# A change to a kernel

A Trainium2 kernel in Tile. Each change is traced through the code before it is run; then its result is given, and at the end why.

## The inputs

From the reference program:

~~~python
kernel_name = 'mk_seq_postln_d1_jaxref_r4_88f30e'
~~~

The reference program's inputs, by name, type and shape:

~~~text
L0_attn_x: float32 [16, 512, 256]
L0_attn_qkv_w: float32 [768, 256]
L0_attn_proj_w: float32 [256, 256]
L0_attn_proj_b: float32 [256]
L0_attn_slopes: float32 [16]
L0_ffn_routing_W: float32 [8, 256]
L0_ffn_expert_bias: float32 [8]
L0_ffn_sW1: float32 [256, 128]
L0_ffn_sb1: float32 [128]
L0_ffn_sW2: float32 [128, 256]
L0_ffn_sb2: float32 [256]
L0_ffn_rW1: float32 [8, 256, 128]
L0_ffn_rb1: float32 [8, 128]
L0_ffn_rW2: float32 [8, 128, 256]
L0_ffn_rb2: float32 [8, 256]
~~~

## The kernel

This version passes the check below. Parts that the changes do not touch are left out, as marked.

~~~python
import math
from collections import deque
from contextlib import ExitStack
import numpy as np
import concourse.bass as bass
import concourse.tile as tile
from concourse import mybir
from concourse.bass import IndirectOffsetOnAxis, ds
from concourse._compat import with_exitstack
F32 = mybir.dt.float32
F32R = mybir.dt.float32r
BF16 = mybir.dt.bfloat16
I32 = mybir.dt.int32
AF = mybir.ActivationFunctionType
ALU = mybir.AluOpType
AX = mybir.AxisListType
PSUM = bass.MemoryType.PSUM
DRAM = bass.MemoryType.DRAM
SP = mybir.EngineType.SP
P = 128
N = 512
C = 256
H = 16
D = 16
E = 8
HID = 128
NT4 = 4
EPS = 1e-5
GROUPS = (6, 5, 3)
RING = 4
ROWS = 54
XW = C + 3
TINY = 2.0 ** -60
LAG = 28
AHEAD = 40
ENG = ("pe", "dve", "act", "pool", "sp", "dma")
DELAY = {"pe": 80, "dve": 270, "act": 290, "pool": 150, "sp": 0, "dma": 1050, None: 0}
AREG = 407
BUFS = {"ml": 1, "xt": 2, "Tsp": 2, "hl": 2, "A": 1, "x1": 1, "xs": 6, "x1c": 2, "row": 1}
SLABS = 25
CAP = {"P": 12, "OT": 2, "half": 1, "z": 3, "th": 2, "wt": 14, "xsT": 4, "ysb": 4}
SPARE = {"wt": 6, "xsT": 1, "half": 1}
SAME = {"pe": 0, "dve": 130, "act": 160, "pool": 110, "sp": 0, "dma": 0}
SPD = 475
BK = (3, 3, 3)
SWD = 1000
REG = 407
STRIDE = 0.8
PV = 4
LATE = (0, 0)
DENSE = 40
END = 100
PRE = 12
EAGER = {"s": 2, "m": 4, "e": 4, "p": 4, "o": 8}
def slot_tiles(batches):
    return (2 * N * batches - E) // P + E
def region(batches):
    return N * batches + P
def shape_constants():
    inv = np.float32(1.0) / np.power(np.float32(10000.0), np.arange(0, D, 2, dtype=np.float32) / np.float32(D)).astype(np.float32)
    fr = (np.arange(N, dtype=np.float32)[:, None] * inv[None, :].astype(np.float32)).astype(np.float32)
    sin, cos = np.sin(fr.astype(np.float64)), np.cos(fr.astype(np.float64))
    rope = np.repeat(np.stack([cos.T, sin.T], axis=1), P // 8, axis=0).astype(np.float32)
    pos = np.arange(N)
    qk = np.zeros((6, 2, N), np.float32)
    for t in range(3):
        qk[2 * t, 0] = pos // P > t
        qk[2 * t + 1, 0] = np.where(pos // P > t, -pos, 0)
        qk[2 * t, 1] = np.where(pos // P == t, pos, 0)
        qk[2 * t + 1, 1] = pos // P == t
    qk = np.concatenate([qk, np.ones((2, 2, N), np.float32)])
    half = np.repeat([[0.0, 1.0]], 27, axis=0).astype(np.float32)
    half[:18] = [1.0, 0.0]
    i = np.arange(P)
    sq = np.stack([np.eye(P), np.minimum(i[:, None] - i[None, :], 0), (i[:, None] < i[None, :]).astype(np.float64)],
                  axis=1).astype(np.float32)
    ramp = np.zeros((P, N + 3 * P), np.float32)
    ramp[:, 3 * P:4 * P] = np.minimum(i[None, :] - i[:, None], 0)
    nt = max(slot_tiles(g) for g in GROUPS)
    row = np.concatenate([E - np.arange(E), np.arange(nt)] + [np.arange(E) * region(g) for g in GROUPS])
    row = row.astype(np.float32)[None, :]
    col = np.arange(P, dtype=np.float32)[:, None]
    return {"c_rope": rope, "c_qk": qk, "c_sq": sq, "c_ramp": ramp, "c_row": row, "c_half": half, "c_col": col}
@with_exitstack
def tile_layer(ctx: ExitStack, tc: tile.TileContext, a: dict, out: bass.AP, groups=GROUPS):
    nc = tc.nc
    x = a["L0_attn_x"]
    NB = x.shape[0]
    assert sum(groups) < NB
    NK = 64 * NB
    NTM = max(slot_tiles(g) for g in groups)
    NR = E + NTM + E * len(groups)
    const = ctx.enter_context(tc.tile_pool(name="const", bufs=1))
    sb1p = ctx.enter_context(tc.tile_pool(name="sb1p", bufs=1))
    sb2p = ctx.enter_context(tc.tile_pool(name="sb2p", bufs=2))
    sbp = ctx.enter_context(tc.tile_pool(name="sbp", bufs=1))
    psp = ctx.enter_context(tc.tile_pool(name="psp", bufs=1, space=PSUM))
    dram = ctx.enter_context(tc.tile_pool(name="dram", bufs=2, space=DRAM))
    dram1 = ctx.enter_context(tc.tile_pool(name="dram1", bufs=1, space=DRAM))
    psO = psp.tile([P, N], F32, name="psOt")
    nc.vector.memset(psO, 0.0)
    banks = deque(psp.tile([P, N], F32, name=f"bank{i}") for i in range(7))
    def split(hi, lo, src):
        nc.scalar.copy(hi, src)
        nc.vector.tensor_sub(lo, src, hi.bitcast(F32))
    def keep(name, shape, dt=F32):
        return const.tile(shape, dt, name=name)
    ident, diag = keep("ident", [P, P]), keep("diag", [P, 2, P], BF16)
    tri, ones = keep("tri", [P, P], BF16), keep("ones", [P, P], BF16)
    ramp = keep("ramp", [P, N + 3 * P])
    rope = keep("rope", [P, 2, N])
    crow, ccol = keep("crow", [P, NR]), keep("ccol", [P, 1])
    ebb, pbb = keep("ebb", [P, E]), keep("pbb", [P, C])
    sb1c, sb1h = keep("sb1c", [P, 1]), keep("sb1h", [P, 1])
    sl, s8, st, rq, fs = (keep(n, [P, H]) for n in ("sl", "s8", "st", "rq", "fs"))
    rqx = keep("rqx", [P, 2, 4, 2])
    fx, one1, nfm = keep("fx", [1, 4, 2, 2, 4]), keep("one1", [1, 1]), keep("nfm", [16, 4])
    WTh, WTl = keep("WTh", [P, 2, 3 * C], F32R), keep("WTl", [P, 2, 3 * C], F32R)
    WPh, WPl = keep("WPh", [P, 2, C], F32R), keep("WPl", [P, 2, C], F32R)
    S1h, S1l = keep("S1h", [P, 2, HID], F32R), keep("S1l", [P, 2, HID], F32R)
    S2 = keep("S2", [P, C])
    rb1, rb1T, rb1Th = keep("rb1", [E, HID]), keep("rb1T", [P, E]), keep("rb1Th", [P, E])
    WR = keep("WR", [P, 2, 2 * E], F32R)
    B2, half = keep("B2", [27, C], F32R), keep("half", [27, 2])
    stk = [keep(f"stk{i}", [P, 3, 2, N], F32R) for i in range(RING)]
    V = [keep(f"V{i}", [P, NT4, H, D + 1]) for i in range(2)]
    zero = keep("zero", [P, XW])
    slabs = deque(keep(f"slab{i}", [P, N]) for i in range(SLABS))
    sreg = [nc.scalar.alloc_register(f"slope{h}") for h in range(H)]
    based = [dram1.tile([N, C], F32, name=f"based{b}") for b in range(sum(groups))]
    xs = [dram1.tile([E * region(max(groups[i::2], default=1)), XW], F32, name=f"xs{i}") for i in range(2)]
    ys = [dram1.tile([slot_tiles(max(groups[i::2], default=1)) * P, C], F32, name=f"ys{i}") for i in range(2)]
    clock, soon, place = [0.0], [0.0], [0]
    free_at = {e: 0.0 for e in ENG}
    tasks, returns = [], []
    room = {"any": 7, "bank": BK[0], "S": BK[1], "T": BK[2], "O": 1, "M": 2, "V": 2, "stk": RING, "ln": 2, "gate": 1, "sg": 2}
    room.update(BUFS, slab=SLABS, **CAP)
    def buf(tag, shape, name, dt=F32):
        return sbp.tile(shape, dt, tag=tag, name=name, bufs=BUFS[tag])
    def need(wait=0, when=None, dep=True, alt=None, **kw):
        use = [(e, kw.pop(e)) for e in list(kw) if e in ENG]
        if kw.get("bank") or kw.get("S") or kw.get("T"):
            kw["any"] = 1
        n = sum(v * (4 if k == "half" else 1) for k, v in kw.items() if k in CAP)
        spare = max([SPARE.get(k, 0) for k, v in kw.items() if k in CAP and v], default=0)
        if n:
            kw["slab"] = n
        return {"use": use, "wait": wait, "when": when, "held": kw, "dep": dep, "alt": alt, "spare": spare}
    def either(cost, **kw):
        return need(pool=2 * cost, alt=("dve", cost), **kw)
    def on(e):
        return {"pool": nc.gpsimd, "dve": nc.vector}[e]
    def dma(size, n=1, regs=0, **kw):
        return need(sp=n * SPD + regs * REG, dma=size / 360, **kw)
    class Task:
        def __init__(self, key, gen, deps, when):
            self.key, self.gen, self.deps, self.when = key, gen, deps, when
            self.want, self.ready, self.done, self.sent = None, soon[0], None, None
        def start(self):
            if self.want is None:
                if any(d.done is None for d in self.deps) or self.when and not self.when():
                    return False
                self.ready = max([self.ready, clock[0] if self.when else 0] + [d.done for d in self.deps])
                self.want = next(self.gen)
                self.ready += self.want["wait"]
            return True
        def engine(self):
            w = self.want
            if not w["use"]:
                return ""
            e = w["use"][0][0]
            if w["alt"] and (place[0] == 0 or place[0] > NK - END) and free_at[w["alt"][0]] <= clock[0]:
                return w["alt"][0]
            if free_at[e] <= clock[0]:
                return e
            if w["alt"] and free_at[w["alt"][0]] <= clock[0] and free_at[e] > clock[0] + w["alt"][1]:
                return w["alt"][0]
            return None
        def can(self):
            w = self.want
            if self.ready > clock[0] or any(room[r] < n + (w["spare"] if r == "slab" else 0) for r, n in w["held"].items()):
                return False
            return w["when"] is None or w["when"]()
        def step(self, e):
            w = self.want
            end, eng, first = clock[0], None, clock[0]
            use = [w["alt"]] if w["alt"] and e == w["alt"][0] else w["use"]
            for eng, cost in use:
                end = free_at[eng] = max(end, free_at[eng]) + cost
                if eng == e:
                    first = end
            for r, n in w["held"].items():
                room[r] -= n
            soon[0] = end + DELAY[eng]
            try:
                self.want = self.gen.send(e)
                u = self.want["use"]
                if not self.want["dep"]:
                    self.ready = first
                elif self.want["dep"] == "start":
                    self.ready = clock[0]
                elif u and u[0][0] == eng:
                    self.ready = end + SAME[eng]
                else:
                    self.ready = soon[0]
                self.ready += self.want["wait"]
            except StopIteration:
                self.done = soon[0]
                tasks.remove(self)
    def add(key, gen, deps=(), when=None):
        t = Task(key, gen, deps, when)
        tasks.append(t)
        return t
    def free(what, n=1):
        returns.append((soon[0], what, n, None))
    def give(bank, what="bank"):
        returns.append((soon[0], what, 1, ("any", banks, [bank])))
    def put(what, *tiles):
        returns.append((soon[0], what, 1, ("slab", slabs, tiles)))
    def done(ts):
        return all(t.done is not None and t.done <= clock[0] for t in ts)
    def run():
        while tasks:
            for r in [r for r in returns if r[0] <= clock[0]]:
                returns.remove(r)
                room[r[1]] += r[2]
                if r[3] is not None:
                    room[r[3][0]] += len(r[3][2])
                    r[3][1].extend(r[3][2])
            best = {}
            for t in tasks:
                if not t.start() or not t.can():
                    continue
                e = t.engine()
                if e is None:
                    continue
                if e not in best or t.key < best[e].key:
                    best[e] = t
            if best:
                soon[0] = clock[0]
                for e, t in best.items():
                    if t.can() and t.engine() == e:
                        t.step(e)
                continue
            later = [r[0] for r in returns] + [f for f in free_at.values()] + [t.ready for t in tasks if t.want is not None]
            later += [d.done for t in tasks if t.want is None for d in t.deps if d.done is not None]
            later = [v for v in later if v > clock[0]]
            assert later, [(t.gen.__name__, t.key, t.want) for t in tasks][:40]
            clock[0] = min(later)
    def one(key, fn, deps=(), **kw):
        def step():
            fn((yield need(**kw)))
        return add(key, step(), deps)
    def load(key, dst, src, size, deps=()):
        def step():
            yield dma(size)
            nc.sync.dma_start(dst, src)
            yield need()
        return add(key, step(), deps)
    def chain(key, *ops, deps=()):
        def step():
            for cost, fn in ops:
                yield need(dve=cost)
                fn()
        return add(key, step(), deps)
    tsv, tsc, stt = nc.vector.tensor_single_scalar, nc.vector.tensor_scalar, nc.vector.scalar_tensor_tensor
    def split(key, hi, lo, src, cost, deps=(), after=None):
        def step():
            yield need(act=cost)
            nc.scalar.copy(hi, src)
            e = yield either(cost)
            on(e).tensor_sub(lo, src, hi.bitcast(F32))
            if after:
                after()
        return add(key, step(), deps)
# ... lines 276 to 278 left out
    def raw_qk():
        yield dma(P * 2 * N * 4, xt=1)
        raw["qk"] = buf("xt", [P, 2, 2, C], "rawqk")
        nc.sync.dma_start(raw["qk"].rearrange("p c f o -> p c (f o)"), a["wT"][:, 0:2 * C].rearrange("(c p) o -> p c o", p=P))
        yield need()
    l_qk = add(-298, raw_qk())
    def spread(q4):
        tsc(fx[:, q4], fs[0:1, q4 * 4:q4 * 4 + 4].rearrange("p (j r) -> p r j", r=2).unsqueeze(3).to_broadcast([1, 2, 2, 4]),
            -1.0, None, op0=ALU.mult)
# ... lines 288 to 302 left out
    def signs():
        yield need(pe=300, bank=1)
        ps = banks.popleft()
        for q4 in range(4):
            nc.tensor.matmul(ps[:16, q4:q4 + 1], lhsT=fx[:, q4].rearrange("p r j t -> p (r j t)"), rhs=one1, start=True, stop=True)
        yield need(dve=70)
        nc.vector.tensor_copy(nfm, ps[:16, 0:4])
        give(ps)
# ... lines 311 to 313 left out
    def scale(f, c):
        v = raw["qk"][:, c, f].rearrange("p (d q k j) -> p d q k j", d=D, q=4, k=2)[:, :, :, 0]
        nc.vector.tensor_mul(v, v, rqx[:, f].unsqueeze(1).to_broadcast([P, D, 4, 2]))
# ... lines 317 to 319 left out
        def parts(f=f):
            o = slice(f * C, f * C + C)
            yield need(act=520)
            nc.scalar.copy(WTh[:, :, o], raw["qk"][:, :, f])
            yield need(dve=602)
            nc.vector.tensor_sub(WTl[:, :, o], raw["qk"][:, :, f], WTh[:, :, o].bitcast(F32))
            if f:
                free("xt")
# ... lines 328 to 330 left out
        def get():
            yield dma(P * N * 4, wt=1)
            slab = slabs.popleft()
            r["w"] = slab.rearrange("p (c o) -> p c o", c=2)[:, :, :hi.shape[2]]
            nc.sync.dma_start(r["w"], src.rearrange("(c p) o -> p c o", p=P))
            yield need()
            yield need(act=520)
            nc.scalar.copy(hi, r["w"])
            e = yield either(602)
            on(e).tensor_sub(lo, r["w"], hi.bitcast(F32))
            put("wt", slab)
# ... lines 342 to 346 left out
    def qkrows():
        yield dma(8 * 4096, x1c=1, Tsp=1)
        b_ = buf("x1c", [8, 2, N], "qkb")
        nc.sync.dma_start(b_, a["c_qk"])
        yield need(dve=1100)
        raw["r"] = buf("Tsp", [8, 2, 2, N], "qkr", F32R)
        nc.vector.tensor_copy(raw["r"], b_.unsqueeze(2).to_broadcast([8, 2, 2, N]))
        free("x1c")
    l_rows = add(-275, qkrows())
    c_stk = []
    def zeros(i, s):
        e = yield either(1000)
        on(e).memset(stk[i].bitcast(F32)[:, s], 0.0)
    def rows(i):
        v = stk[i].bitcast(F32)
        r = raw["r"].bitcast(F32)
        for par in range(2):
            yield need(sp=650, dma=140, dep=par == 0)
            nc.sync.dma_start(v[par * ROWS + 48:par * ROWS + ROWS, 0:2 + par:1 + par], r[0:6])
            yield need(sp=650, dma=30, dep=False)
            nc.sync.dma_start(v[2 * ROWS + 2 * par:2 * ROWS + 2 * par + 2, 1 + par], r[6:8, 0])
        yield need()
        if i == RING - 1:
            free("Tsp")
# ... lines 371 to 374 left out
    def squares():
        yield dma(P * 3 * P * 4, xt=1)
        q_ = buf("xt", [P, 3, P], "sq")
        nc.sync.dma_start(q_, a["c_sq"])
        yield need(dve=135)
        nc.vector.tensor_copy(ident, q_[:, 0])
        yield need(dve=202, dep=False)
        nc.vector.tensor_copy(diag, q_[:, 0:2])
        yield need(dve=135, dep=False)
        nc.vector.tensor_copy(tri, q_[:, 2])
        free("xt")
# ... lines 386 to 418 left out
    def front(b):
        s_ = {}
        due = 64 * b - LAG
        def load():
            yield dma(N * C * 4, xt=1)
            s_["x"] = buf("xt", [P, 2, N], f"x{b}")
            nc.sync.dma_start(s_["x"], a["xT"][b].rearrange("(c p) n -> p c n", p=P))
            yield need(Tsp=1)
            s_["xT"] = buf("Tsp", [P, 2, 2, N], f"xT{b}", F32R)
            s_["nx"], s_["nT"] = 2, 8
        def last(key, what):
            s_[key] -= 1
            if s_[key] == 0:
                free(what)
        def xT(c):
            hi, lo = s_["xT"][:, 0, c], s_["xT"][:, 1, c]
            yield need(act=520)
            nc.scalar.copy(hi, s_["x"][:, c])
            e = yield either(602)
            on(e).tensor_sub(lo, s_["x"][:, c], hi.bitcast(F32))
            last("nx", "xt")
# ... lines 440 to 452 left out
        def room_for(hf):
            yield need(half=1)
        def sine(hf, h):
            e = yield either(602)
            v = s_["v", hf, h] = slabs.popleft()
            on(e).tensor_mul(v, s_["u", hf, 1 - h], rope[:, 1])
        def turn(hf, h):
# ... lines 460 to 467 left out
            if hf not in s_:
                s_[hf] = dram.tile([2 * P, 2, N], F32, tag=f"hld{hf}", name=f"hld{b}_{hf}")
# ... lines 470 to 481 left out
        def va():
            yield need(V=1)
        def vv(t):
            yield need(pe=654, bank=1)
            ps = banks.popleft()
            for c in range(2):
                for i, (s, w) in enumerate(((0, WTh), (0, WTl), (1, WTh))):
                    nc.tensor.matmul(ps[:, :C], lhsT=s_["xT"][:, s, c, t * P:(t + 1) * P], rhs=w[:, c, 2 * C:],
                                     start=c == 0 and i == 0, stop=c == 1 and i == 2)
            last("nT", "Tsp")
            yield need(act=264)
            nc.scalar.copy(V[b % 2][:, t, :, 0:D], ps[:, :C].rearrange("p (h d) -> p h d", d=D))
            give(ps)
        def stack(hf, qd):
            g = 4 * b + 2 * hf + qd
            for par in range(2):
                yield dma(3 * 64 * N * 4, 3, stk=1 - par, dep=False)
                src = s_[hf].rearrange("p s n -> (p s n)").rearrange("(d a k m) -> d a k m", d=D, a=4, k=4)[:, qd * 2 + par]
                for r, sl_ in enumerate((slice(0, 3, 2), slice(0, 4, 3), slice(1, 3, 1))):
                    r0 = par * ROWS + r * 16
                    dst = stk[g % RING].bitcast(F32)[r0:r0 + 16, 0:2 + par:1 + par]
                    nc.sync.dma_start(dst.rearrange("p s j n -> p s (j n)"), src[:, sl_])
            yield need()
# ... lines 505 to 518 left out
    def s_parts(k):
        g, i = divmod(k, 16)
        return g, i, i // 8, (i // 2) % 4, i % 2
    def s_mm(k):
        g, i, jj, qt, par = s_parts(k)
        if i == 0:
            Mt[g] = sb2p.tile([P, 16], F32, tag="M", name=f"M{g}")
        ps = St[k] = banks.popleft()
        st_ = stk[g % RING]
        nc.tensor.matmul(ps, lhsT=st_[:2 * ROWS, 0, jj, qt * P:(qt + 1) * P], rhs=st_[:2 * ROWS, 1 + par, jj, :],
                         start=True, stop=True)
    def s_max(k):
        g, i, jj, qt, par = s_parts(k)
        col = par * 8 + jj * 4 + qt
        h = (g % 4) * 4 + jj * 2 + par
        ps = St.pop(k)
        give(ps, "S")
        nc.vector.tensor_tensor_reduce(ps, ps, ramp[:, (3 - qt) * P:(3 - qt) * P + N], fs[:, h:h + 1], -3.0e38,
                                       ALU.add, ALU.max, Mt[g][:, col:col + 1])
    def m_path(g):
# ... lines 539 to 550 left out
        md = dram.tile([2, 16, P], F32, tag="md", name=f"md{g}")
# ... lines 552 to 558 left out
    def t_parts(k):
        g, i = divmod(k, 16)
        return g, i, i // 8, (i // 4) % 2, i % 4
    def t_mm(k):
        g, i, qh, kp, hh = t_parts(k)
        jj, par = hh // 2, hh % 2
        ps = Tt[k] = banks.popleft()
        st_ = stk[g % RING]
        for kk in range(2):
            kt = kp * 2 + kk
            nc.tensor.matmul(ps[:, kk * 256:kk * 256 + 256], lhsT=st_[:2 * ROWS + 4, 1 + par, jj, kt * P:(kt + 1) * P],
                             rhs=st_[:2 * ROWS + 4, 0, jj, qh * 256:qh * 256 + 256], start=kk == 0, stop=kk == 1 and qh != kp)
    def t_diag(k):
        g, i, qh, kp, hh = t_parts(k)
        if qh == kp:
            nc.tensor.matmul(Tt[k].rearrange("p (a n) -> p a n", a=4)[:, 0::3], lhsT=diag[:, 0],
                             rhs=diag[:, 1].unsqueeze(1).to_broadcast([P, 2, P]), start=False, stop=True)
    def t_exp(k):
        g, i, qh, kp, hh = t_parts(k)
        pt = slabs.popleft()
        give(Tt[k], "T")
        nc.scalar.activation(pt, Tt.pop(k), AF.Exp, scale=sreg[(g % 4) * 4 + hh])
        pts.append(pt)
    def pv(k):
        g, i, qh, kp, hh = t_parts(k)
        pp = [pts.popleft() for hh in range(4)]
        for t in pp:
            put("P", t)
        for kk in range(2):
            for hh in range(4):
                nc.tensor.matmul(psO[32 * hh:32 * hh + D + 1, qh * 256:qh * 256 + 256],
                                 lhsT=V[g // 4 % 2][:, kp * 2 + kk, (g % 4) * 4 + hh, :], rhs=pp[hh][:, kk * 256:kk * 256 + 256],
                                 start=kp == 0 and kk == 0, stop=kp == 1 and kk == 1)
    def o_copy(k):
        g = k // 16
        b = g // 4
        OT[g] = slabs.popleft()
        nc.scalar.copy(OT[g], psO)
        if g % 4 == 0:
            AB[b] = {}
            AB[b]["alloc"] = add(16 * g, o_alloc(b))
        done_o[g] = add(16 * g + 20, o_part(g), [AB[b]["alloc"]])
        if g % 4 == 3:
            back(b)
    def o_alloc(b):
        yield need(A=1)
        AB[b]["A"] = buf("A", [P, NT4, C], f"A{b}")
    def o_part(g):
# ... lines 607 to 613 left out
        rc = sb2p.tile([P, NT4, 4], F32, tag="rc", name=f"rc{g}")
# ... lines 615 to 620 left out
    def rsqrt_guess(y, v):
        yield need(dve=73)
        nc.vector.tensor_single_scalar(y.bitcast(I32), v.bitcast(I32), 1, op=ALU.logical_shift_right)
        yield need(dve=73)
        nc.vector.tensor_scalar(y.bitcast(I32), y.bitcast(I32), -1.0, float(0x5F3759DF), op0=ALU.mult, op1=ALU.add)
    def tiny(fast, **kw):
        return need(**{"dve": 75} if fast else {"pool": 166}, **kw)
    def rsqrt(y, v, tmp, fast):
        eng = nc.vector if fast else nc.gpsimd
        for _ in range(3):
            yield tiny(fast)
            eng.tensor_mul(tmp, y, y)
            yield tiny(fast)
            eng.tensor_mul(tmp, tmp, v)
            yield tiny(fast)
            eng.tensor_scalar(tmp, tmp, -0.5, 1.5, op0=ALU.mult, op1=ALU.add)
            yield tiny(fast)
            eng.tensor_mul(y, y, tmp)
    def layernorm(dst, src, tag, first, fast):
        bs = []
        for t in range(NT4):
            yield need(dve=327, ln=int(t == 0), dep=t == 0)
            if t == 0:
                mv = sb2p.tile([P, NT4, 2], F32, tag="mv", name=f"mv{tag}")
            bs.append(sb2p.tile([P, 6], F32, tag="bs", name=f"bs{tag}_{t}", bufs=5))
# ... lines 646 to 649 left out
        ve = sb2p.tile([P, NT4], F32, tag="ve", name=f"ve{tag}")
        rs = sb2p.tile([P, NT4], F32, tag="rs", name=f"rs{tag}")
        tm = sb2p.tile([P, NT4], F32, tag="tm", name=f"tm{tag}")
# ... lines 653 to 681 left out
    GR = {}
    def group(gi):
        if gi not in GR:
            nt = groups[gi] * NT4
            GR[gi] = {"oh": [sb1p.tile([P, nt, E], F32, tag=f"g_oh{r}", name=f"oh{r}_{gi}") for r in range(2)],
                      "sf": sb1p.tile([P, 2, nt], F32, tag="g_sf", name=f"sf_{gi}"),
                      "cnt": sb1p.tile([P, E], F32, tag="g_cnt", name=f"cnt_{gi}", bufs=2),
                      "off": crow[:, E + NTM + gi * E:E + NTM + (gi + 1) * E],
                      "first": True, "scats": [], "tasks": []}
        return GR[gi]
    def back(b):
        s_ = {}
# ... lines 694 to 696 left out
        def xb():
            yield dma(N * C * 4, xt=1)
            s_["xb"] = buf("xt", [P, NT4, C], f"xb{b}")
            nc.sync.dma_start(s_["xb"], x[b].rearrange("(t p) c -> p t c", p=P))
            yield need(pool=2303)
            nc.gpsimd.tensor_add(s_["xb"], s_["xb"], pbb.unsqueeze(1).to_broadcast([P, NT4, C]))
        def alloc(dst, n):
            yield need(Tsp=1)
            s_[dst] = buf("Tsp", [P, 2, 2, N], f"{dst}{b}", F32R)
            s_["n" + dst] = n
        def last(key, what):
            s_[key] -= 1
            if s_[key] == 0:
                free(what)
# ... lines 711 to 741 left out
        def ln1():
            yield need(x1=1)
            s_["x1"] = buf("x1", [P, NT4, XW], f"x1_{b}")
            s_["nx1"] = 1 if b not in slotted else 2
            yield from layernorm(s_["x1"], s_["xb"], f"a{b}", True, b not in slotted)
        def router():
# ... lines 748 to 764 left out
            lg = s_["lg"] = sb2p.tile([P, NT4, E], F32, tag="lg", name=f"lg{b}")
# ... lines 766 to 771 left out
        def gt(shape, nm, dt=F32, bufs=1):
            return sb1p.tile(shape, dt, tag=f"t_{nm}", name=f"{nm}{b}", bufs=bufs)
        def b3(t):
            return t.unsqueeze(2).to_broadcast([P, NT4, E])
# ... lines 776 to 813 left out
            yield need(dve=119)
            nc.vector.reciprocal(z, z)
            yield need(dve=77)
            nc.vector.tensor_mul(z, z, e)
            yield need(dve=77)
            nc.vector.tensor_mul(q, z, z)
            yield need(dve=73)
            nc.vector.tensor_scalar(p, q, 1.0 / (17 * 4 ** 8), None, op0=ALU.mult)
            for k in range(7, 0, -1):
                yield need(dve=77)
                nc.vector.scalar_tensor_tensor(p, p, 1.0 / ((2 * k + 1) * 4 ** k), q, op0=ALU.add, op1=ALU.mult)
            yield need(dve=77)
            nc.vector.scalar_tensor_tensor(p, p, 1.0, z, op0=ALU.add, op1=ALU.mult)
            yield need(dve=77)
            nc.vector.scalar_tensor_tensor(p, m, 0.0, p, op0=ALU.max, op1=ALU.add)
            yield from rsqrt_guess(q, p)
            fast = b not in slotted or place[0] > NK - END
            eng = nc.vector if fast else nc.gpsimd
            yield from rsqrt(q, p, z, fast)
            g = gt([P, 2, NT4], "g")
            yield tiny(fast)
            eng.tensor_mul(g, q, p)
            if b in slotted:
                gh = gt([P, 2, NT4], "gh")
                x1 = s_["x1"]
                yield tiny(fast)
                eng.tensor_scalar(gh, g, 0.5, None, op0=ALU.mult)
                yield tiny(fast)
                eng.tensor_copy(x1[:, :, C], gh[:, 1])
                yield tiny(fast, dep=False)
                eng.tensor_sub(x1[:, :, C + 1], gh[:, 0], gh[:, 1])
                yield tiny(fast, dep=False)
                eng.tensor_copy(x1[:, :, C + 2], mm[:, 0])
            s_["gg"] = g
        def coef():
            g = s_["gg"]
            cf = s_["cf"] = gt([P, NT4, E], "cf")
            w = gt([P, NT4, E], "w")
            yield need(dve=204)
            nc.vector.tensor_mul(cf, s_["oh"][0], b3(g[:, 0]))
            nc.vector.tensor_mul(w, s_["oh"][1], b3(g[:, 1]))
            yield need(dve=102)
            nc.vector.tensor_add(cf, cf, w)
            cs = gt([P, NT4, 27], "cs", F32R)
            csf = cs.bitcast(F32)
            yield need(pool=900)
            nc.gpsimd.memset(csf[:, :, 8:9], 1.0)
            nc.gpsimd.memset(csf[:, :, 17:18], 0.0)
            nc.gpsimd.memset(csf[:, :, 26:27], 1.0)
            nc.gpsimd.tensor_copy(cs[:, :, 0:8], cf)
            nc.gpsimd.tensor_sub(cs[:, :, 9:17], cf, csf[:, :, 0:8])
            nc.gpsimd.tensor_copy(cs[:, :, 18:26], cf)
            yield need(pe=436, bank=1)
            ps = banks.popleft()
            for t in range(NT4):
                nc.tensor.transpose(ps[:27, t * P:(t + 1) * P], csf[:, t, :], ident)
            yield need(act=478, row=1)
            s_["cT"] = buf("row", [27, N], f"cT{b}", F32R)
            nc.scalar.copy(s_["cT"], ps[:27])
            give(ps)
            last("ngate", "gate")
        def slots():
            g = group(gi)
            oh = s_["oh"]
            A = gt([P, NT4, E], "A", BF16)
            yield need(dve=100)
            nc.vector.tensor_add(A, oh[0], oh[1])
            yield need(pe=60, bank=1)
            ps = banks.popleft()
            Af = A.rearrange("p t e -> p (t e)")
            for t in range(NT4):
                nc.tensor.matmul(ps[:, (t + 1) * E:(NT4 + 1) * E].rearrange("p (t e) -> p t e", e=E), lhsT=ones,
                                 rhs=A[:, t:t + 1].to_broadcast([P, NT4 - t, E]), start=t == 0, stop=False)
            nc.tensor.matmul(ps[:, E:NT4 * E], lhsT=tri, rhs=Af[:, E:], start=False, stop=False)
            nc.tensor.matmul(ps[:, :E], lhsT=tri, rhs=Af[:, :E], start=False, stop=True)
            base = gt([P, NT4, E], "base")
            w = gt([P, NT4, E], "w2")
            s_["idx"] = gt([P, 2, NT4], "idx", I32, 2)
            c0 = g["off"] if g["first"] else g["cnt"]
            g["first"] = False
            yield need(dve=180)
            nc.vector.tensor_add(base, ps[:, :NT4 * E].rearrange("p (t e) -> p t e", e=E), c0.unsqueeze(1).to_broadcast([P, NT4, E]))
            nc.vector.tensor_add(g["cnt"], ps[:, NT4 * E:(NT4 + 1) * E], c0)
            give(ps)
            for r in range(2):
                sf = g["sf"][:, r, bi * NT4:(bi + 1) * NT4]
                yield need(dve=102)
                nc.vector.tensor_mul(w, oh[r], base)
                yield need(dve=102)
                nc.vector.tensor_reduce(sf, w, axis=AX.X, op=ALU.add)
                yield need(dve=71)
                nc.vector.tensor_copy(s_["idx"][:, r], sf)
            last("ngate", "gate")
        def scat():
            g = group(gi)
            for r in range(2):
                for t in range(NT4):
                    yield need(pool=1080, dma=368, dep=False)
                    ins = nc.gpsimd.indirect_dma_start(out=xs[gi % 2][:, :],
                                                       out_offset=IndirectOffsetOnAxis(ap=s_["idx"][:, r, t:t + 1], axis=0),
                                                       in_=s_["x1"][:, t, :], in_offset=None)
                    scatter_order(ins, g["scats"])
            yield need(wait=SWD)
            last("nx1", "x1")
        def shared():
            for c in range(2):
                yield need(pe=648, bank=1 - c, z=1 - c)
                if c == 0:
                    ps = banks.popleft()
                for i, (w, s) in enumerate(((S1h, 0), (S1h, 1), (S1l, 0))):
                    nc.tensor.matmul(ps, lhsT=w[:, c, :], rhs=s_["x1T"][:, s, c, :], start=c == 0 and i == 0, stop=c == 1 and i == 2)
            last("nx1T", "Tsp")
            yield need(act=571)
            z = s_["z"] = slabs.popleft()
            nc.scalar.activation(z, ps, AF.Identity, bias=sb1c)
            yield need(act=571, th=1, dep=False)
            th = slabs.popleft()
            nc.scalar.activation(th, ps, AF.Tanh, scale=0.5, bias=sb1h)
            give(ps)
            yield need(dve=602)
            nc.vector.scalar_tensor_tensor(z, th, 1.0, z, op0=ALU.add, op1=ALU.mult)
            put("th", th)
            s_["nz"] = 2
        def base(hv):
            for tt in range(2):
                yield need(pe=536, bank=1 - tt)
                if tt == 0:
                    ps = banks.popleft()
                t = hv * 2 + tt
                o_ = ps[:, tt * C:(tt + 1) * C]
                nc.tensor.matmul(o_, lhsT=s_["z"][:, t * P:(t + 1) * P], rhs=S2, start=True, stop=False)
                nc.tensor.matmul(o_, lhsT=s_["cT"][:, t * P:(t + 1) * P], rhs=B2, start=False, stop=True)
            s_["nz"] -= 1
            if s_["nz"] == 0:
                put("z", s_["z"])
            s_["nr"] = s_.get("nr", 2)
            last("nr", "row")
            yield need(dve=602)
            nc.vector.tensor_add(s_["xb"][:, hv * 2:hv * 2 + 2], s_["x1"][:, hv * 2:hv * 2 + 2, 0:C],
                                 ps.rearrange("p (t c) -> p t c", t=2))
            give(ps)
            s_["nb"], s_["nq"] = s_.get("nb", 2), s_.get("nq", 2) - 1
            if s_["nq"] == 0:
                last("nx1", "x1")
            if b in slotted:
                yield dma(256 * C * 4)
                nc.sync.dma_start(based[b][hv * 256:hv * 256 + 256].rearrange("(t p) c -> p t c", p=P), s_["xb"][:, hv * 2:hv * 2 + 2])
                yield need()
                last("nb", "xt")
            else:
                s_["nb"] -= 1
        def dense_w(e):
            yield dma(P * N * 4, wt=1, hl=1)
            w = s_["w", e] = slabs.popleft()
            nc.sync.dma_start(w, a["w12"][e])
            yield need(act=307)
            h = s_["wh", e] = buf("hl", [P, 2, N], f"dh{b}_{e}", F32R)
            nc.scalar.copy(h[:, 0, 0:2 * HID], w[:, 0:2 * HID])
            yield need(dve=335)
            nc.vector.tensor_sub(h[:, 1, 0:2 * HID], w[:, 0:2 * HID], h[:, 0, 0:2 * HID].bitcast(F32))
        def dense_1(e):
            for c in range(2):
                yield need(pe=648, bank=1 - c, z=1 - c)
                if c == 0:
                    ps = banks.popleft()
                h = s_["wh", e]
                for i, (w, s) in enumerate(((0, 0), (0, 1), (1, 0))):
                    nc.tensor.matmul(ps, lhsT=h[:, w, c * HID:(c + 1) * HID], rhs=s_["x1T"][:, s, c, :],
                                     start=c == 0 and i == 0, stop=c == 1 and i == 2)
            free("hl")
            last("nx1T", "Tsp")
            yield need(act=571)
            z = s_["z", e] = slabs.popleft()
            nc.scalar.activation(z, ps, AF.Identity, bias=rb1T[:, e:e + 1])
            yield need(act=571, th=1, dep=False)
            th = slabs.popleft()
            nc.scalar.activation(th, ps, AF.Tanh, scale=0.5, bias=rb1Th[:, e:e + 1])
            give(ps)
            yield need(dve=602)
            nc.vector.scalar_tensor_tensor(z, th, 1.0, z, op0=ALU.add, op1=ALU.mult)
            put("th", th)
            s_["nz", e] = 2
        def dense_2(e, hv):
            yield need(pe=854, bank=1)
            ps = banks.popleft()
            for tt in range(2):
                t = hv * 2 + tt
                nc.tensor.matmul(ps[:, tt * C:(tt + 1) * C], lhsT=s_["z", e][:, t * P:(t + 1) * P], rhs=s_["w", e][:, 2 * HID:],
                                 start=True, stop=True)
            s_["nz", e] -= 1
            if s_["nz", e] == 0:
                put("z", s_["z", e])
                put("wt", s_["w", e])
            for tt in range(2):
                t = hv * 2 + tt
                yield need(dve=396, dep=tt == 0)
                nc.vector.scalar_tensor_tensor(s_["xb"][:, t], ps[:, tt * C:(tt + 1) * C], s_["cfh"][:, t, e:e + 1], s_["xb"][:, t],
                                               op0=ALU.mult, op1=ALU.add)
            give(ps)
        def dense_c():
            cfh = s_["cfh"] = gt([P, NT4, E], "cfh")
            yield need(dve=100)
            nc.vector.tensor_scalar(cfh, s_["cf"], 0.5, None, op0=ALU.mult)
            last("ngate", "gate")
        def dense_o():
            yield from layernorm(s_["xb"], s_["xb"], f"b{b}", False, True)
            yield dma(N * C * 4)
            nc.sync.dma_start(out[b].rearrange("(t p) c -> p t c", p=P), s_["xb"])
            yield need()
            free("xt")
        tb = add(due - 14, xb(), c_late)
        to = c_late + [done_o[4 * b + i] for i in range(4)]
        s_["A"] = AB[b]["A"]
        t0 = add(due + 2, alloc("AT", 2), to)
        ta = [add(due + 4 + c, tsp("A", "AT", c), [t0]) for c in range(2)]
        tp = [add(due + 6 + h, proj(h), ta + [tb]) for h in range(2)]
        tl = add(due + 8, ln1(), tp)
        t0 = add(due + 10, alloc("x1T", 2 + (E if b not in slotted else 0)), [tl])
        tx = [add(due + 10 + c, tsp("x1", "x1T", c), [t0]) for c in range(2)]
        tr = add(due + 14, router(), tx)
        t2_ = add(due + 16, top2(), [tr] + ([gplan[gi - 1]] if gi > 0 else []))
        tv_ = add(due + 18, gates(), [t2_])
        tg = add(due + 22, coef(), [tv_])
        th = add(due + 18, shared(), tx)
        tz = [add(due + 26 + 3 * hv, base(hv), [th, tg]) for hv in range(2)]
        if b in slotted:
            ts = add(due + 18, slots(), [t2_])
            tc_ = add(due + 24, scat(), [ts, tv_] + (gread[gi - 2] if gi >= 2 else []))
            group(gi)["tasks"].append([ts, tc_, tz])
            if bi == groups[gi] - 1:
                experts(gi, due + 30 + (LATE[gi - len(groups)] if gi + len(LATE) >= len(groups) else 0))
        else:
            tcf = add(due + 24, dense_c(), [tg])
            d2, w0 = [], []
            later = DENSE if b < NB - 1 else 0
            for e in range(E):
                w0 = [add(due - 30 + e + later, dense_w(e), w0)]
                d1 = add(due + 30 + 4 * e + later, dense_1(e), tx + w0)
                for hv in range(2):
                    d2.append(add(due + 31 + 4 * e + hv + later, dense_2(e, hv), [d1, tcf] + tz))
            add(due + 64, dense_o(), d2)
    gread, gdone = {}, {}
    def experts(gi, due):
        nb = groups[gi]
        nt = nb * NT4
        NT = slot_tiles(nb)
        X, Y = xs[gi % 2], ys[gi % 2]
        g = group(gi)
        s_ = {}
        def gt(shape, nm, dt=F32, bufs=1):
            return sb1p.tile(shape, dt, tag=f"g_{nm}", name=f"{nm}_{gi}", bufs=bufs)
        def plan():
            off, cnt = g["off"], g["cnt"]
            c0 = gt([P, E], "c0")
            ni = gt([P, E], "ni", I32)
            ci = gt([1, E], "ci", I32, 2)
            en = [gt([P, E + 1], f"en{i}") for i in range(2)]
            yield need(dve=71)
            nc.vector.tensor_copy(ci, cnt[0:1])
            yield need(dve=71, dep=False)
            nc.vector.tensor_sub(c0, cnt, off)
            yield need(dve=75)
            nc.vector.tensor_scalar(ni, c0, float(P - 1), None, op0=ALU.add)
            yield need(dve=75)
            nc.vector.tensor_single_scalar(ni, ni, 7, op=ALU.arith_shift_right)
            nc.vector.memset(en[0][:, 0:1], 0.0)
            yield need(dve=75)
            nc.vector.tensor_copy(en[0][:, 1:], ni)
            q = 0
            for sh in (1, 2, 4):
                yield need(dve=140)
                nc.vector.tensor_copy(en[1 - q][:, :sh], en[q][:, :sh])
                nc.vector.tensor_add(en[1 - q][:, sh:], en[q][:, sh:], en[q][:, :E + 1 - sh])
                q = 1 - q
            en = en[q]
            dl = gt([P, E], "dl")
            ge = gt([P, NT, E], "ge")
            ef = gt([P, NT], "ef")
            e8 = s_["e8"] = gt([P, NT], "e8", F32, 2)
            tl = crow[:, E:E + NT]
            yield need(dve=480)
            nc.vector.scalar_tensor_tensor(dl, en[:, 0:E], float(P), off, op0=ALU.mult, op1=ALU.subtract)
            nc.vector.tensor_tensor(ge, tl.unsqueeze(2).to_broadcast([P, NT, E]),
                                    en[:, 1:E + 1].unsqueeze(1).to_broadcast([P, NT, E]), op=ALU.is_ge)
            yield need(dve=480)
            nc.vector.tensor_reduce(ef, ge, axis=AX.X, op=ALU.add)
            s_["ei"] = gt([1, NT], "ei", I32, 2)
            s_["ri"] = gt([1, NT], "ri", I32, 2)
            eo = gt([E, NT], "eo")
            yield need(dve=110)
            nc.vector.tensor_scalar(ef, ef, float(E - 1), None, op0=ALU.min)
            yield need(dve=310)
            nc.vector.tensor_scalar(e8, ef, -1.0, float(E), op0=ALU.mult, op1=ALU.add)
            nc.vector.tensor_copy(s_["ei"], ef[0:1])
            nc.vector.tensor_scalar(eo, ef[:E], ccol[:E], None, op0=ALU.is_equal)
            g1 = ge[0:1]
            rf = gt([1, NT], "rf")
            yield need(dve=480)
            nc.vector.tensor_tensor(g1, e8[0:1].unsqueeze(2).to_broadcast([1, NT, E]),
                                    crow[0:1, 0:E].unsqueeze(1).to_broadcast([1, NT, E]), op=ALU.is_equal)
            yield need(dve=480)
            nc.vector.tensor_mul(g1, g1, dl[0:1].unsqueeze(1).to_broadcast([1, NT, E]))
            yield need(dve=480)
            nc.vector.tensor_reduce(rf, g1, axis=AX.X, op=ALU.add)
            yield need(dve=110)
            nc.vector.scalar_tensor_tensor(rf, tl[0:1], float(P), rf, op0=ALU.mult, op1=ALU.subtract)
            yield need(dve=110)
            nc.vector.tensor_scalar(rf, rf, cnt[0:1, E - 1:E], None, op0=ALU.min)
            yield need(dve=110)
            nc.vector.tensor_copy(s_["ri"], rf)
            yield need(pe=100, bank=1)
            ps = banks.popleft()
            nc.tensor.matmul(ps[:, :NT], lhsT=rb1, rhs=eo, start=True, stop=True)
            s_["bb"] = gt([P, NT], "bb", F32, 2)
            yield need(dve=120)
            nc.vector.tensor_copy(s_["bb"], ps[:, :NT])
            give(ps)
            w = gt([P, nt, E], "w")
            sd = gt([P, nt], "sd")
            s_["idx"] = gt([P, 2, nt], "idx", I32, 2)
            for r in range(2):
                yield need(dve=240)
                nc.vector.tensor_mul(w, g["oh"][r], dl.unsqueeze(1).to_broadcast([P, nt, E]))
                yield need(dve=240)
                nc.vector.tensor_reduce(sd, w, axis=AX.X, op=ALU.add)
                yield need(dve=100)
                nc.vector.tensor_add(s_["idx"][:, r], sd, g["sf"][:, r])
            for e in range(E):
                yield dma(P * XW * 4, regs=1, dep=e == 0)
                r = nc.values_load(ci[0:1, e:e + 1], engines=[SP], min_val=0, max_val=E * region(nb) - P,
                                   skip_runtime_bounds_check_because="at most 512 rows of a batch go to one expert")
                ins = nc.sync.dma_start(X[ds(r, P), :], zero)
                for o_ in g["scats"]:
                    tc.declare_no_dep(ins.ins, o_, reason="the zeros lie after the rows of an expert")
                g["scats"].append(ins.ins)
            yield need()
        def blk(t0, deps, before, due):
            n = min(4, NT - t0)
            z_ = {}
            def ld():
                yield need(xsT=2)
                z_["xT"] = [slabs.popleft() for c in range(2)]
            def ldx():
                z_["x"], z_["w"] = [], []
                for k in range(n):
                    yield dma(P * (XW + N) * 4, 2, 2, xs=1, wt=1, dep=k == 0)
                    r = nc.values_load(s_["ri"][0:1, t0 + k:t0 + k + 1], engines=[SP], min_val=0, max_val=E * region(nb) - P,
                                       skip_runtime_bounds_check_because="at most 512 rows of a batch go to one expert")
                    xg = buf("xs", [P, XW], f"xg{gi}_{t0}_{k}")
                    ins = nc.sync.dma_start(xg, X[ds(r, P), :])
                    after_scatters(ins, g["scats"])
                    z_["x"].append(xg)
                    e = nc.values_load(s_["ei"][0:1, t0 + k:t0 + k + 1], engines=[SP], min_val=0, max_val=E - 1,
                                       skip_runtime_bounds_check_because="the expert of a tile is clamped to the last one")
                    w = slabs.popleft()
                    nc.sync.dma_start(w, a["w12"][ds(e, 1)].rearrange("o p c -> p (o c)"))
                    z_["w"].append(w)
                yield need()
            def tr(c):
                yield need(pe=109 * n, bank=1)
                ps = banks.popleft()
                for k in range(n):
                    nc.tensor.transpose(ps[:, k * P:(k + 1) * P], z_["x"][k][:, c * P:(c + 1) * P], ident)
                yield need(act=467)
                nc.scalar.copy(z_["xT"][c][:, :n * P], ps[:, :n * P])
                give(ps)
            def gate():
                yield need(pool=330, sg=1)
                sg = z_["g"] = sb2p.tile([P, 4], F32, tag="sg", name=f"sg{gi}_{t0}")
                for k in range(n):
                    if k:
                        yield need(pool=330, dep=False)
                    nc.gpsimd.tensor_scalar(sg[:, k:k + 1], z_["x"][k][:, C + 2:C + 3], s_["e8"][:, t0 + k:t0 + k + 1],
                                            z_["x"][k][:, C + 1:C + 2], op0=ALU.is_equal, op1=ALU.mult)
                    yield need(pool=166)
                    nc.gpsimd.tensor_add(sg[:, k:k + 1], sg[:, k:k + 1], z_["x"][k][:, C:C + 1])
                    free("xs")
            def st1():
                for k in range(n):
                    yield need(pe=427, bank=1 if k == 0 else 0, z=1 if k == 0 else 0)
                    if k == 0:
                        ps = banks.popleft()
                    for c in range(2):
                        nc.tensor.matmul(ps[:, k * P:(k + 1) * P], lhsT=z_["w"][k][:, c * HID:(c + 1) * HID], rhs=z_["xT"][c][:, k * P:(k + 1) * P],
                                         start=c == 0, stop=c == 1)
                for t in z_["xT"]:
                    put("xsT", t)
                yield need(act=251 * min(2, n))
                z = z_["h"] = slabs.popleft()
                for k in range(n):
                    if k == 2:
                        yield need(act=251 * (n - 2), dep=False)
                    nc.scalar.activation(z[:, k * P:(k + 1) * P], ps[:, k * P:(k + 1) * P], AF.Identity,
                                         bias=s_["bb"][:, t0 + k:t0 + k + 1])
                give(ps)
                yield need(act=509, th=1)
                th = slabs.popleft()
                nc.scalar.activation(th[:, :n * P], z[:, :n * P], AF.Tanh, scale=0.5)
                yield need(dve=602)
                nc.vector.scalar_tensor_tensor(z[:, :n * P], th[:, :n * P], 1.0, z[:, :n * P], op0=ALU.add, op1=ALU.mult)
                put("th", th)
# ... lines 1215 to 1254 left out
            def c0():
                yield dma(N * C * 4, x1c=1)
                z_["x1"] = buf("x1c", [P, NT4, C], f"x1c{b}")
                nc.sync.dma_start(z_["x1"], based[b].rearrange("(t p) c -> p t c", p=P))
                yield need()
            def gat():
                for r in range(2):
                    for t in range(NT4):
                        yield need(pool=1038, dma=364, dep=False)
                        k = bi * NT4 + t
                        nc.gpsimd.indirect_dma_start(out=z_["x1"][:, t], out_offset=None, in_=Y[:, :],
                                                     in_offset=IndirectOffsetOnAxis(ap=s_["idx"][:, r, k:k + 1], axis=0),
                                                     compute_op=ALU.add)
                yield need(wait=SWD)
            def ln2():
                yield from layernorm(z_["x1"], z_["x1"], f"b{b}", False, False)
                yield dma(N * C * 4)
                nc.sync.dma_start(out[b].rearrange("(t p) c -> p t c", p=P), z_["x1"])
                yield need()
                free("x1c")
# ... lines 1275 to 1292 left out
    pad = const.tile([1, 1], F32, name="pad")
    def scatter_order(ins, group):
        nc.gpsimd.memset(pad, 0.0)
        for o_ in group:
            tc.declare_no_dep(ins.ins, o_, reason="the rows of two scatters are never the same")
        group.append(ins.ins)
    def after_scatters(ins, group):
        for o_ in group:
            tc.add_manual_dep(ins.ins, o_.name, mybir.DependencyInfo(mybir.DependencyClass.Sync, mybir.DependencyReason.DATA),
                              reason="every scatter ends before the rows are read")
# ... lines 1303 to 1306 left out
    def over(d, k):
        return lambda: k in d and d[k] <= clock[0]
    def scores():
        for k in range(NK):
            g = k // 16
            yield need(pe=216, S=1, M=int(k % 16 == 0),
                       when=lambda: g in done_k and done([done_k[g]]) and k <= at_t[0] + AHEAD)
            s_mm(k)
            end_s[k] = soon[0]
            at_s[0] = k + 1
            ts.key = k + 1 - LAG - EAGER["s"]
    def maxima():
        for k in range(NK):
            yield need(dve=671, when=over(end_s, k), dep=False)
            s_max(k)
            tm.key = k + 1 - LAG - EAGER["m"]
            if k % 16 == 15:
                done_m[k // 16] = add(k - LAG - 20, m_path(k // 16), [c_nf, c_sq])
    def weights():
        for k in range(NK):
            g, i, qh, kp, hh = t_parts(k)
            yield need(pe=218 + 109 * (qh == kp), T=1, when=lambda: g in done_m and done([done_m[g]]))
            t_mm(k)
            t_diag(k)
            end_t[k] = soon[0]
            place[0] = at_t[0] = k + 1
            tw.key = k + 1
            if k % 16 == 15:
                free("stk")
    def exps():
        for k in range(NK):
            yield need(act=478, P=1, when=over(end_t, k), dep=False)
            t_exp(k)
            end_e[k] = soon[0]
            te.key = k + 1 - EAGER["e"]
    def products():
        for k in range(PV - 1, NK, PV):
            b = k // 64
            yield need(pe=983 * PV // 4 + 87, O=int(k % 16 == PV - 1), when=lambda: k in end_e and end_e[k] <= clock[0] and done(done_v[b]))
            for i in range(k - PV + 4, k + 1, 4):
                pv(i)
            tp.key = k + PV - EAGER["p"]
            if k % 16 == 15:
                end_pv[k // 16] = soon[0]
            if k % 64 == 63:
                free("V")
    def outputs():
        for g in range(NK // 16):
            yield need(act=478, OT=1, when=over(end_pv, g), dep=False)
            o_copy(16 * g + 15)
            free("O")
            to.key = 16 * g + 31 - EAGER["o"]
# ... lines 1359 to 1364 left out
_PACKED = ('L0_attn_qkv_w', 'L0_attn_proj_w', 'L0_ffn_routing_W', 'L0_ffn_rW1', 'L0_ffn_rW2', 'L0_ffn_sb2', 'L0_ffn_rb2')
_INS = ['L0_attn_x', 'L0_attn_qkv_w', 'L0_attn_proj_w', 'L0_attn_proj_b', 'L0_attn_slopes', 'L0_ffn_routing_W',
        'L0_ffn_expert_bias', 'L0_ffn_sW1', 'L0_ffn_sb1', 'L0_ffn_sW2', 'L0_ffn_sb2', 'L0_ffn_rW1', 'L0_ffn_rb1',
        'L0_ffn_rW2', 'L0_ffn_rb2']
def build(nc, arrays, groups=GROUPS):
    args = {}
    w1, w2 = arrays['L0_ffn_rW1'], arrays['L0_ffn_rW2']
    w1 = w1.reshape(E, 2, P, HID).transpose(0, 2, 1, 3).reshape(E, P, 2 * HID)
    wq = arrays['L0_attn_qkv_w']
    wqk = wq[:2 * C].reshape(2, 2, 2, 2, 2, 2, 8, C).transpose(7, 1, 5, 6, 2, 4, 0, 3).reshape(C, 2 * C)
    laid = {"w12": np.concatenate([w1, w2], axis=2), "wT": np.concatenate([wqk, wq[2 * C:].T], axis=1),
            "pT": arrays['L0_attn_proj_w'].T, "rWT": arrays['L0_ffn_routing_W'].T, "rb1T": arrays['L0_ffn_rb1'].T,
            "b2": np.concatenate([arrays['L0_ffn_rb2'], arrays['L0_ffn_sb2'][None]] * 3), "xT": arrays['L0_attn_x'].transpose(0, 2, 1)}
    arrays = {n: v for n, v in arrays.items() if n not in _PACKED}
    arrays.update({n: np.ascontiguousarray(v) for n, v in laid.items()})
    arrays.update(shape_constants())
    for name, v in arrays.items():
        args[name] = nc.dram_tensor(f"in_{name}_dram", v.shape, mybir.dt.from_np(v.dtype), kind="ExternalInput").ap()
    o = nc.dram_tensor("out_0_dram", arrays["L0_attn_x"].shape, F32, kind="ExternalOutput").ap()
    with tile.TileContext(nc) as tc:
        tile_layer(tc, args, o, groups)
    return {f"in_{n}_dram": v for n, v in arrays.items()}
def kernel(**inputs):
    import concourse.bacc as _bacc
    from concourse.bass_utils import run_bass_kernel_spmd as _run
    nc = _bacc.Bacc("TRN2", target_bir_lowering=False, num_devices=1)
    arrays = {n: np.ascontiguousarray(inputs[n]) for n in _INS}
    feeds = build(nc, arrays)
    r = _run(nc, [feeds], core_ids=[0])
    return r.results[0]["out_0_dram"]
~~~

## The check

Each version is built for the chip and then run in the instruction-level simulator with its race detector on. The run must end, and the outputs must be finite and agree with the reference within bounds. A version can fail by a data race, a semaphore race, a deadlock, NaN or inf, wrong values, a read of memory that it has not written, or a refusal by the build. The simulator fills memory that was never written with NaN and refuses most reads of bytes that still belong to an earlier tile. Tile gives a tile its slot at its first write; tiles of one tag take their slots in the order in which the code first writes them, while other ready work may be reordered; a deadlock over slots is found when the kernel is built.

## Change 1, to the kernel above

~~~diff
--- before.py
+++ after.py
@@ -47,7 +47,7 @@
 REG = 407
 STRIDE = 0.8
 PV = 4
-LATE = (0, 0)
+LATE = (60, 60)
 DENSE = 40
 END = 100
 PRE = 12
~~~

### Trace

1. The diff has one hunk: `LATE = (0, 0)` becomes `LATE = (60, 60)`. No tile shape, pool tag, bank, semaphore or index names it. Its one printed use is in `back(b)`, in the second argument of `experts(gi, due + 30 + (...))`.

2. Which groups move? `GROUPS = (6, 5, 3)`, so `len(groups)` is 3 and the test is `gi + 2 >= 3`.
   - gi=0: 2 >= 3 is false, so the term is 0.
   - gi=1: the index is 1-3 = -2, giving `LATE[0]` = 60.
   - gi=2: the index is -1, giving `LATE[1]` = 60.

   Both indices are legal. For gi=1 the last batch is b=10, due = 640-28 = 612 if `back` uses front's formula (its own lines are left out), and the base key goes from 642 to 702. For gi=2, b=13 gives 804+30 = 834, now 894.

3. What does a key do? `run()` takes `if e not in best or t.key < best[e].key`. A larger key loses ties for an engine; it does not gate. Dependencies are held by `any(d.done is None for d in self.deps)`, and rooms by `can()`. The emitted program order therefore changes for groups 1 and 2, while declared dependencies remain.

4. Can group 2 overwrite group 1's one-buffer tiles `g_oh0`, `g_oh1` and `g_sf` before the later plan reads them? `t2_` has `[gplan[gi - 1]] if gi > 0`, so top2 of batch 11 waits for `gplan[1]`. `slots()` depends on `t2_`. A late plan delays these writers. Closed by that dependency.

5. Does that wait form a cycle among rooms? Batch 11 then holds `x1` (room 1), one `xt`, and a `z` from `shared()`. The printed `plan()` asks for DVE, PE with one bank, and SP/DMA for its zero rows: no x1, gate, xt or z. A bank is returned by every printed holder after its own evacuation, without waiting on a plan. `base` takes its bank only after `tg`. So plan 1 can proceed once an engine is free. `x1` being 1 stops batch 12 from taking a second `z` through `shared`. No room cycle is seen in the printed lines.

6. Two-buffer plan tiles: `ci`, `e8`, `ei`, `ri`, `bb` and expert `idx` have bufs 2. Plan 2 takes group 0's slots. Group 0 keeps its keys and plan 2 gets a later one, so its readers have more time to be emitted. Group 1 uses the other slot. The shift moves away from this hazard.

7. DRAM: `xs[0]` is shared by groups 0 and 2. Batch 11's `scat` depends on `gread[gi - 2]` = `gread[0]`, which is unshifted. Group 1 alone uses `xs[1]`. Reads call `after_scatters(ins, g["scats"])` with a Sync dependency on every recorded scatter. Plan appends its eight zero writes to the same list. `based[b]` is one tile per batch, so a late combine cannot meet another batch's base.

8. Expert buffers: `xs` has room 6, and `free("xs")` follows the last printed read of each row in `gate`; whether `tr` precedes it rests on the blk lines left out. `wt`, `z`, `th` and `xsT` come from the slab deque and return through `put`, so another interleaving still pops only returned slabs. `SPARE` guards the common slab count as before.

9. Layernorm is the place without full room cover. `tag="bs"` has bufs=5, but `ln` is 2, and each layernorm makes four `bs` tiles. Could an `ln2` with key shifted by 60 be preempted by `ln1` or `dense_o` after its first stats? The keys permit it: 1+4 live tiles fill five slots, and a sixth first write before the first aggregate would wait on a reader emitted later, which the build would reject as a slot deadlock. Where the readers of `bs` stand is in left-out lines of layernorm. This interleaving also needs particular simulated times, and an `ln2` against a better-keyed `ln1` already exists for groups with zero shift. The suspicion stays open as a possibility, not a demonstrated failure.

10. End of run: `while tasks:` drains everything, including late expert tasks after place reaches NK. Keys have no upper bound. `assert later` fires only if nothing is pending in time, and step 5 found no such cycle. Values: gather additions for a row may shift in time, but the order r=0 then r=1 stays within `gat()`; `fast` selects the engine for the same operations in `rsqrt`.

11. Weighing: the change is a priority shift that leaves dependencies intact. The riskiest access is group 2's overwrite of `g_oh`/`g_sf` against the later plan of group 1, closed by `[gplan[gi - 1]]`. The remaining risk is a slot deadlock on `bs` from a new interleaving, which the printed lines do not establish. The forecast is a pass.

Verdict before the run: it passes the check (chance of passing: 77 in 100).

### Result

The version deadlocked.

~~~text
DeadlockException: Deadlock detected!
Tile cfh15_18676 (needed by I-18680, InstTensorScalarPtr from kernel.py::1016) is waiting for a slot of tag 't_cfh' of pool 'sb1p' (bufs=1); all of that tag's slots are held by cfh14_17685.
If the tiles on a line above must be live at the same time, raise bufs= for their tag or give some of them another tag.
  line 1392, in kernel: feeds = build(nc, arrays)
  line 1384, in build: with tile.TileContext(nc) as tc:
~~~

## Trying a fix

The first write of `cfh15_18676`, in `dense_c`, waits for the one `t_cfh` slot, which `cfh14_17685` holds. Every `dense_2` of batch 14 reads that tile, but `last("ngate", "gate")` in `dense_c` frees `gate` earlier, and batch 15's `dense_c` depends only on `tg`. With due 868 and 932, batch 14's `dense_2` keys are 939+4e+hv, up to 968; batch 15's `dense_c` has 956. Readers from e=5 on already rank later. `LATE[1]` moves group 2's base key up by 60, likely delaying these readers through shared engines and slabs. A repair needs a separate tile for each overlapping dense batch. Holding batch 15's `dense_c` back instead could leave its `dense_1` tasks holding the three `z` rooms that batch 14 needs.

~~~diff
--- before.py
+++ after.py
@@ -1012,5 +1012,5 @@
             give(ps)
         def dense_c():
-            cfh = s_["cfh"] = gt([P, NT4, E], "cfh")
+            cfh = s_["cfh"] = gt([P, NT4, E], "cfh", F32, 2)
             yield need(dve=100)
             nc.vector.tensor_scalar(cfh, s_["cf"], 0.5, None, op0=ALU.mult)
~~~

Two slots let `cfh14` and `cfh15` live together, so batch 15's write no longer needs batch 14's readers to end. Groups cover 14 batches, and the names point to 14 and 15 as the only dense ones. The second slot adds 4*8*4 = 128 bytes per partition, with the exact free space not printed. The other risk is a later deadlock hidden by this one, such as `bs` with five slots under two layernorms. A pass is more likely. Chance of passing: 77 in 100.

The patched version passed the check.

The run confirms that a second `t_cfh` slot cures the fault with `LATE = (60, 60)` kept; the patched version was not run on a chip. It adds no order and gives up 128 bytes per partition. It does not prove the emitted order. The cause states "due 868 and 932" flatly, but they use `front`'s formula, a guess at `back`'s left-out line. "A repair needs a separate tile" was too strong: an order that puts batch 14's readers before batch 15's write would also meet the slot rule, and the possible hold-up on the `z` rooms was not tried. `bs`, with five slots under two `ln` rooms, remains a place to check.

## Why change 1 failed

The rule, from the check's text and the message: when all of a tag's slots are held, one of them must be released by accesses that do not have to wait behind the next tile's first write. `tcf` depends only on `[tg]`, so neither a room nor a dependency supplied that order here. In the passing kernel, by the printed lines, only the keys and the simulated times could keep it. The exact emitted order is not printed.

On a chip. The build stops while the instructions are being ordered, so no program exists and nothing reaches a chip.

The trace in hindsight. No step visited `dense_c` and `dense_2`. Step 3 rightly said that a key "does not gate", but step 5 followed only rooms, and step 6 followed only two-buffer plan tiles. Neither asked which `bufs=1` tiles of the dense batches outlive their room. Step 9 called `bs` "the place without full room cover", as if it were the only one; `cfh` is another. The keys could have been estimated from the printed `add(...)` calls and the `due` formula of `front`, and `DENSE = 40` shows batch 14's dense work pushed into batch 15's. Step 11's "leaves dependencies intact" missed that this order had no dependency to keep. For deadlock, step 10 weighed only `assert later`, which does not look at Tile's slots. Step 11 was wrong to name `bs` as the remaining slot risk, and its forecast of a pass was wrong. The patched version leaves `bs` alone and passed, so that suspicion did not come true in this run.

To carry over. When a change shifts task priorities in a hand-written emission scheduler, list each tag whose tiles can have readers after their room is freed, or that no room covers, and count the tiles that can be live at once against its slots. Where they can exceed the slots, look for a dependency or a room that puts the readers before the next first write. Keys alone do not settle it, since a ready task with a worse key can still be emitted first.
